# A change to a kernel

A Trainium2 kernel in Tile for eight cores. Each change is traced through the code before it is run; then its result is given, and at the end why.

## The inputs

From the reference program:

~~~python
kernel_name = 'mk_sandwich_d1_jaxref_r2_dba93c'
_drawn_inputs = setup_float32
def setup_float32(seed: int=0):
    np.random.seed(seed)
    _w = jnp.asarray
    def _L0_attn_setup():
        import math
        import jax, jax.numpy as jnp
        import numpy as np
        B, S, D, H = (2, 1024, 512, 16)
        HD = D // H
        key = jax.random.key(0)
        k1, k2, k3 = jax.random.split(key, 3)
        h = jax.random.normal(k1, (B, S, D), dtype=jnp.float32)
        Wqvk = jax.random.normal(k2, (D, 3 * D), dtype=jnp.float32) * (1.0 / math.sqrt(D))
        Wo = jax.random.normal(k3, (D, D), dtype=jnp.float32) * (1.0 / math.sqrt(D))
        return {'h': h, 'Wqvk': Wqvk, 'Wo': Wo}
    _L0_attn_in = _L0_attn_setup()
    def _L0_ffn_setup():
        import jax, jax.numpy as jnp
        import numpy as np
        B, S, D_MODEL, D_FF = (4, 1024, 512, 2048)
        def _quantum_transform(hidden, theta, w_real, w_imag):
            imag = w_imag * jnp.sin(theta + hidden * 0.1)
            quantum_phase = jnp.cos(theta) * w_real + jnp.sin(theta) * w_imag
            return hidden + quantum_phase * imag * 0.1
        key = jax.random.key(0)
        ks = jax.random.split(key, 8)
        return {'x': jax.random.normal(ks[0], (B, S, D_MODEL), dtype=jnp.float32), 'W1': jax.random.normal(ks[1], (D_MODEL, D_FF), dtype=jnp.float32) * (1.0 / np.sqrt(D_MODEL)), 'b1': jnp.zeros((D_FF,), dtype=jnp.float32), 'quantum_phases': jax.random.normal(ks[2], (D_FF,), dtype=jnp.float32) * (2.0 * np.pi), 'quantum_weights_real': jax.random.normal(ks[3], (D_FF,), dtype=jnp.float32) * 0.1, 'quantum_weights_imag': jax.random.normal(ks[4], (D_FF,), dtype=jnp.float32) * 0.1, 'W2': jax.random.normal(ks[5], (D_FF, D_MODEL), dtype=jnp.float32) * (1.0 / np.sqrt(D_FF)), 'b2': jnp.zeros((D_MODEL,), dtype=jnp.float32)}
    _L0_ffn_in = _L0_ffn_setup()
    _d = {'L0_attn_h': _L0_attn_in['h'], 'L0_attn_Wqvk': _L0_attn_in['Wqvk'], 'L0_attn_Wo': _L0_attn_in['Wo'], 'L0_ffn_W1': _L0_ffn_in['W1'], 'L0_ffn_b1': _L0_ffn_in['b1'], 'L0_ffn_quantum_phases': _L0_ffn_in['quantum_phases'], 'L0_ffn_quantum_weights_real': _L0_ffn_in['quantum_weights_real'], 'L0_ffn_quantum_weights_imag': _L0_ffn_in['quantum_weights_imag'], 'L0_ffn_W2': _L0_ffn_in['W2'], 'L0_ffn_b2': _L0_ffn_in['b2']}
    _x0 = _d['L0_attn_h']
    _d['L0_attn_h'] = jax.random.normal(jax.random.fold_in(jax.random.key(0), 1), (8, 1024, 512), dtype=_x0.dtype)
    del _x0
    return _d
def setup_float32(seed=0):
    import zlib
    import numpy as np
    out = dict(_drawn_inputs(seed))
    spreads = {'L0_ffn_b1': (0.0, 0.1), 'L0_ffn_b2': (0.0, 0.1)}
    factors = {'L0_ffn_quantum_phases': 8.0,
     'L0_ffn_quantum_weights_real': 39.4,
     'L0_ffn_quantum_weights_imag': 8.0}
    for name, (base, spread) in spreads.items():
        noise = np.random.default_rng([zlib.crc32(name.encode()), seed]).standard_normal(out[name].shape)
        drawn = base * np.exp(spread * noise) if base else spread * noise
        out[name] = jnp.asarray(drawn.astype(out[name].dtype))
    for name, factor in factors.items():
        out[name] = (out[name] * factor).astype(out[name].dtype)
    return out
def setup_inputs():
    return {k: jnp.asarray(v).astype(jnp.bfloat16) for k, v in setup_float32(0).items()}
~~~

## The kernel

This version passes the check below.

~~~python
import math
import concourse.bass as bass
import concourse.tile as tile
from concourse import mybir
from concourse.kernels.custom_comms.operand import get_peer_info
from concourse.libnrt import PhysicalAddress, logical_to_physical_core_id
BF = mybir.dt.bfloat16
F32 = mybir.dt.float32
F16 = mybir.dt.float16
ACT = mybir.ActivationFunctionType
ALU = mybir.AluOpType
S, D, H, HD, FF = 1024, 512, 16, 32, 2048
NT = S // 128
NK = D // 128
NF = FF // 128
EPS = 1e-5
SCALE = 1.0 / math.sqrt(D)
TWO_PI = 6.283185
I32, I16 = mybir.dt.int32, mybir.dt.int16
TURN = 65536.0
LIMIT = 60.0
NORM_DELAY = 8000
def input_shard_spec():
    return {"L0_attn_h": (("core_a", "core_b", "hbm"), None, None)}
def kernel(tc, ins, outs):
    nc = tc.nc
    out = outs[0]
    x_d = ins["L0_attn_h"]
    with (
        tc.sbuf_pool(name="const", bufs=1) as cp,
        tc.sbuf_pool(name="act", bufs=1) as ap,
        tc.sbuf_pool(name="work", bufs=2) as wp,
        tc.sbuf_pool(name="small", bufs=6) as sp,
        tc.psum_pool(name="ps", bufs=1) as pp,
    ):
        E = mybir.EngineType
        x = ap.tile([128, NT, D], BF, name="x")
        xv = x_d[0].rearrange("(t p) d -> p t d", p=128)
        wq, wv, wk = (cp.tile([128, NK, D], BF, name=n) for n in ("wq", "wv", "wk"))
        wqv = ins["L0_attn_Wqvk"].rearrange("(k p) n -> p k n", p=128)
        wo = cp.tile([128, NK, D], BF, name="wo")
        w1 = cp.tile([128, NK, FF], BF, name="w1")
        w2 = cp.tile([128, NF, D], BF, name="w2")
        vecs = cp.tile([64, 128], BF, name="vecs")
        b2 = cp.tile([128, D], BF, name="b2")
        for t in range(4):
            (nc.sync, nc.scalar)[t % 2].dma_start(out=x[:, t, :], in_=xv[:, t, :])
        nc.sync.dma_start(out=wv[:], in_=wqv[:, :, D : 2 * D])
        nc.scalar.dma_start(out=wk[:], in_=wqv[:, :, 2 * D :])
        nc.sync.dma_start(out=wq[:], in_=wqv[:, :, 0:D])
        nc.sync.dma_start(out=x[:, 4:8, :], in_=xv[:, 4:8, :])
        for i, n in enumerate(
            ("L0_ffn_quantum_phases", "L0_ffn_quantum_weights_real", "L0_ffn_quantum_weights_imag", "L0_ffn_b1")
        ):
            nc.sync.dma_start(out=vecs[16 * i : 16 * i + 16, :], in_=ins[n].rearrange("(t p) -> t p", p=128))
        nc.sync.dma_start(out=wo[:], in_=ins["L0_attn_Wo"].rearrange("(k p) n -> p k n", p=128))
        nc.sync.dma_start(out=w1[:], in_=ins["L0_ffn_W1"].rearrange("(k p) n -> p k n", p=128))
        nc.sync.dma_start(out=w2[:], in_=ins["L0_ffn_W2"].rearrange("(k p) n -> p k n", p=128))
        nc.sync.dma_start(out=b2[:], in_=ins["L0_ffn_b2"][:].partition_broadcast(128))
        ident = cp.tile([128, 128], BF, name="ident")
        nc.vector.memset(ident[:], 1.0)
        nc.gpsimd.affine_select(
            out=ident[:], in_=ident[:], pattern=[[-1, 128]], compare_op=ALU.is_equal, fill=0.0, base=0, channel_multiplier=1
        )
        epst = cp.tile([128, 1], F32, name="epst")
        nc.vector.memset(epst[:], EPS)
        mhalf = cp.tile([128, 1], F32, name="mhalf")
        nc.vector.memset(mhalf[:], -0.5)
        v = ap.tile([128, NT, H, HD + 1], BF, name="v")
        nc.gpsimd.memset(v[:, :, :, HD : HD + 1], 1.0)
        x1 = mine = ap.tile([128, NT, D], BF, name="x1")
        o = ap.tile([128, NT, D], BF, name="o")
        warm = o[:, 0, :]
        nc.vector.memset(warm, 1.0)
        def mm_tile(dt=F32):
            t = pp.tile([128, 512], dt, name="mm", tag="mm", bufs=2)
            return t
        def low_half(i32):
            return i32.bitcast(I16).rearrange("p (n two) -> p n two", two=2)[:, :, 0]
        vt = cp.tile([128, 64], F32, name="vt")
        turns = cp.tile([128, 2, 16], F32, name="turns")
        amp = cp.tile([128, 16], F32, name="amp")
        ph, wr, wi, b1 = (vt[:, 16 * i : 16 * i + 16] for i in range(4))
        def consts():
            vt_ps = mm_tile(BF)
            nc.tensor.transpose(vt_ps[:, :64], vecs[:], ident[:64, :64])
            nc.vector.tensor_copy(vt[:], vt_ps[:, :64])
            for c in range(2):
                nc.vector.tensor_scalar(turns[:, c, :], ph, TURN / (2 * math.pi), c * TURN / 4, ALU.mult, ALU.add)
        def amplitudes():
            sc_i = cp.tile([128, 2, 16], I32, name="sc_i")
            nc.vector.tensor_copy(sc_i[:], turns[:])
            sc = cp.tile([128, 2, 16], F32, name="sc")
            sin = nc.scalar.activation(
                sc[:],
                low_half(sc_i[:].rearrange("p a b -> p (a b)")).rearrange("p (a b) -> p a b", a=2),
                ACT.Sin,
                scale=TWO_PI / TURN,
            )
            chain("sin", sin)
            tmp = cp.tile([128, 16], F32, name="tmp")
            nc.vector.tensor_mul(amp[:], sc[:, 1, :], wr)
            nc.vector.tensor_mul(tmp[:], sc[:, 0, :], wi)
            nc.vector.tensor_add(amp[:], amp[:], tmp[:])
            nc.vector.tensor_mul(amp[:], amp[:], wi)
            nc.vector.tensor_scalar(amp[:], amp[:], 0.1, None, ALU.mult)
        fill = []
        clock = [0.0]
        credit = [0.0]
        def add(cost, fn, label=None):
            fill.append((0.0, cost, fn, label))
        def put(delay, cost, fn):
            fill.insert(0, (clock[0] + delay, cost, fn, None))
        def do(item):
            fill.remove(item)
            item[2]()
            clock[0] += item[1]
        def run(budget):
            credit[0] += budget
            while credit[0] > 0:
                item = next((f for f in fill if f[0] <= clock[0]), None)
                if item is None:
                    credit[0] = 0.0
                elif credit[0] > 0.5 * item[1]:
                    do(item)
                    credit[0] -= item[1]
                else:
                    break
        def finish():
            while fill:
                do(next((f for f in fill if f[0] <= clock[0]), fill[0]))
        def need(label):
            for item in [f for f in fill if f[3] == label]:
                do(item)
        def moments(src):
            st = sp.tile([128, 6], F32, name="st")
            nc.vector.bn_stats(st[:], src)
            mv = sp.tile([128, 2], F32, name="mv")
            nc.vector.bn_aggr(mv[:], st[:])
            return mv
        def stats(src):
            mv = moments(src)
            rs = sp.tile([128, 1], F32, name="rs")
            ve = sp.tile([128, 1], F32, name="ve")
            nc.gpsimd.tensor_scalar(ve[:], mv[:, 1:2], EPS, None, ALU.add)
            nc.gpsimd.tensor_tensor(rs[:], ve[:], mhalf[:], ALU.pow)
            return mv, rs
        def stats_sqrt(src):
            mv = moments(src)
            rs = sp.tile([128, 1], F32, name="rs")
            chain("sqrt", nc.scalar.activation(rs[:], mv[:, 1:2], ACT.Sqrt, bias=epst[:]))
            nc.vector.reciprocal(rs[:], rs[:])
            return mv, rs
        def normed(src, mv, rs, name, on_act=False):
            xn = wp.tile([128, D], BF, name=name, tag=name, bufs=2 if name == "yn" else 4)
            if on_act:
                nm = sp.tile([128, 1], F32, name="nm")
                nc.gpsimd.tensor_scalar(nm[:], mv[:, 0:1], rs[:], -1.0, ALU.mult, ALU.mult)
                nc.scalar.activation(xn[:], src, ACT.Identity, bias=nm[:], scale=rs[:])
            else:
                nc.vector.tensor_scalar(xn[:], src, mv[:, 0:1], rs[:], ALU.subtract, ALU.mult)
            return xn
        def transp(src, dst, on_act=False):
            ps = mm_tile(BF)
            for k in range(NK):
                nc.tensor.transpose(ps[:, k * 128 : k * 128 + 128], src[:, k * 128 : k * 128 + 128], ident[:])
            (nc.scalar.copy if on_act else nc.vector.tensor_copy)(dst, ps[:].rearrange("p (k n) -> p k n", k=NK))
        def matmuls(pairs, evac, label=None):
            def group():
                ps = mm_tile()
                for n, (lhsT, rhs) in enumerate(pairs):
                    nc.tensor.matmul(
                        ps[:], lhsT() if callable(lhsT) else lhsT, rhs, start=n == 0, stop=n == len(pairs) - 1
                    )
                evac(ps)
            add(265 * len(pairs), group, label)
        xnT = [ap.tile([128, NK, 512], BF, name=f"xnT{g}", tag=f"xnT{g}", bufs=1) for g in range(2)]
        qT = ap.tile([128, 4, S], BF, name="qT", tag="wide0", bufs=1)
        kT = ap.tile([128, 4, S], BF, name="kT", tag="wide1", bufs=1)
        def ln1(g):
            out = []
            for t in range(4):
                src = x[:, g * 4 + t, :]
                xn = normed(src, *(stats if g else stats_sqrt)(src), "xa")
                out.append(lambda xn=xn, t=t: transp(xn, xnT[g][:, :, t * 128 : t * 128 + 128], g == 0))
            return out
        def proj_qk(g, hg):
            c = hg * 128
            for w, dst in ((wk, kT), (wq, qT)):
                matmuls(
                    [(w[:, k, c : c + 128], xnT[g][:, k, :]) for k in range(NK)],
                    lambda ps, dst=dst: (nc.scalar.copy if g == 0 and hg == 0 else nc.vector.tensor_copy)(
                        dst[:, hg, g * 512 : g * 512 + 512], ps[:]
                    ),
                    f"qk{g}{hg}",
                )
        def proj_v(g, t):
            matmuls(
                [(xnT[g][:, k, t * 128 : t * 128 + 128], wv[:, k, :]) for k in range(NK)],
                lambda ps: nc.scalar.copy(v[:, g * 4 + t, :, 0:HD], ps[:].rearrange("p (h e) -> p h e", h=H)),
                f"v{g * 4 + t}",
            )
        prev = {}
        def chain(kind, inst):
            if prev.get("kind", kind) != kind:
                prev["wall"] = prev["last"]
            if "wall" in prev:
                tc.add_manual_dep(
                    inst.ins,
                    prev["wall"].ins.name,
                    mybir.DependencyInfo(mybir.DependencyClass.NoSync, mybir.DependencyReason.DATA),
                    reason="few table switches",
                )
            prev["kind"], prev["last"] = kind, inst
        def scores(unit):
            n = len(unit)
            pt = wp.tile([128, 4, 512], BF, name="pt", tag="pt", bufs=6)
            pss = [pp.tile([128, 2, 512], F32, name="scp", tag="scp", bufs=3) for _ in range(2)]
            for c, (i, hg, tb) in enumerate(unit):
                for j in range(4):
                    nc.tensor.matmul(
                        pss[j // 2][:, j % 2, c * 128 : c * 128 + 128],
                        kT[32 * j : 32 * j + 32, hg, tb * 128 : tb * 128 + 128],
                        qT[32 * j : 32 * j + 32, hg, i * 128 : i * 128 + 128],
                        start=True,
                        stop=True,
                    )
            for half in range(2):
                ex = nc.scalar.activation(
                    pt[:, 2 * half : 2 * half + 2, : n * 128], pss[half][:, :, : n * 128], ACT.Exp, scale=SCALE
                )
                chain("exp", ex)
            for c, (i, hg, tb) in enumerate(unit):
                if i == tb:
                    dg = pt[:, :, c * 128 : c * 128 + 128]
                    nc.gpsimd.affine_select(
                        out=dg, in_=dg, pattern=[[0, 4], [1, 128]], compare_op=ALU.is_ge, fill=0.0, base=0, channel_multiplier=-1
                    )
            return pt
        rcs = cp.tile([128, NT, H], F32, name="rcs")
        def attn_out(part, where):
            po = mm_tile()
            m = len(part)
            for n, (i, hg) in enumerate(part):
                for j in range(4):
                    for tb in range(i + 1):
                        pt, c = where[i, hg, tb]
                        nc.tensor.matmul(
                            po[:, n * 132 + j * 33 : n * 132 + j * 33 + 33],
                            pt[:, j, c * 128 : c * 128 + 128],
                            v[:, tb, hg * 4 + j, :],
                            start=tb == 0,
                            stop=tb == i,
                        )
            pv = po[:, : m * 132].rearrange("p (n h e) -> p n h e", n=m, h=4)
            i, hg = part[0]
            if m == 1 or part[1][1] == hg:
                rc = rcs[:, i : i + m, hg * 4 : hg * 4 + 4]
            else:
                rc = rcs[:, i, hg * 4 : (hg + m) * 4].rearrange("p (n h) -> p n h", n=m)
            nc.vector.reciprocal(rc, pv[:, :, :, HD])
            if m == 1 or part[1][1] == hg:
                dst = o[:, i : i + m, hg * 128 : hg * 128 + 128].rearrange("p n (h e) -> p n h e", h=4)
            else:
                dst = o[:, i, hg * 128 : (hg + m) * 128].rearrange("p (n h e) -> p n h e", n=m, h=4)
            nc.vector.tensor_mul(dst, pv[:, :, :, 0:HD], rc.unsqueeze(3).broadcast_to([128, m, 4, HD]))
        def attention(triples, needs, budget, after):
            where = {}
            late = []
            count = {}
            units = [triples[u : u + 4] for u in range(0, len(triples), 4)]
            for u in range(len(units) + 2):
                for unit in units[u : u + 2]:
                    for tr in unit:
                        needs(*tr)
                if u < len(units):
                    pt = scores(units[u])
                    clock[0] += 1060
                    for c, tr in enumerate(units[u]):
                        where[tr] = (pt, c)
                    late.append([(i, hg) for i, hg, tb in units[u] if i == tb])
                for i, hg in [p for ps in late[:2] for p in ps] if u >= 1 else []:
                    need(f"v{i}")
                if u >= 2:
                    done = late.pop(0)
                    while done:
                        m = 1
                        if len(done) > 1 and (done[1][0] == done[0][0]) != (done[1][1] == done[0][1]):
                            m = 2
                        part, done = done[:m], done[m:]
                        attn_out(part, where)
                        for i, _ in part:
                            clock[0] += 4 * (i + 1) * 28
                            count[i] = count.get(i, 0) + 1
                            if count[i] == 4:
                                after(i)
                clock[0] = max(clock[0], u * 1810)
                run(budget(u))
        ok = cp.tile([128, 2, NT * H], BF, name="ok")
        def range_check():
            flat = rcs[:].rearrange("p a b -> p (a b)")
            nc.vector.tensor_scalar(ok[:, 0, :], flat, math.exp(-LIMIT), None, ALU.is_ge)
            nc.vector.tensor_scalar(ok[:, 1, :], flat, math.exp(LIMIT), None, ALU.is_le)
            nc.vector.tensor_tensor(ok[:, 0, :], ok[:, 0, :], ok[:, 1, :], ALU.mult)
        def range_flag():
            ps = mm_tile()
            nc.tensor.matmul(ps[0:1, :128], v[:, 0, 0, HD : HD + 1], ok[:, 0, :], start=True, stop=True)
            least = cp.tile([1, 1], F32, name="least")
            nc.vector.tensor_reduce(out=least[:], in_=ps[0:1, :128], axis=mybir.AxisListType.X, op=ALU.min)
            flag = cp.tile([1, 1], I32, name="flag")
            nc.vector.tensor_scalar(flag[:], least[:], 127.5, None, ALU.is_lt)
            return flag
        def exact():
            work = [wp.tile([128, 4, 512], BF, name="pt", tag="pt", bufs=6) for _ in range(2)]
            p, pT = (work[0][:, 2 * n : 2 * n + 2, :].rearrange("p a b -> p (a b)") for n in range(2))
            future = work[1][:].rearrange("p a b -> p (a b)")[:, : 15 * 128]
            slow_q = work[1][:].rearrange("p a b -> p (a b)")[:, 15 * 128 :]
            ks = slow_k[:]
            nc.gpsimd.memset(future, -3e38)
            nc.gpsimd.affine_select(
                out=future,
                in_=future,
                pattern=[[1, 15 * 128]],
                compare_op=ALU.is_gt,
                fill=0.0,
                base=-896,
                channel_multiplier=-1,
            )
            sc = pp.tile([128, 2, 512], F32, name="scp", tag="scp", bufs=3)
            po = mm_tile()
            flat = sc[:].rearrange("p a b -> p (a b)")
            pw = po[:].bitcast(BF)
            with tc.For_i(0, NT) as i, tc.For_i(0, 4) as hg:
                nc.vector.tensor_copy(
                    slow_q, qT[:, bass.ds(hg, 1), bass.ds(i * 128, 128)].rearrange("p a b -> p (a b)")
                )
                nc.vector.tensor_copy(ks, kT[:, bass.ds(hg, 1), :].rearrange("p a b -> p (a b)"))
                for j in range(4):
                    rows = slice(32 * j, 32 * j + 32)
                    for g in range(2):
                        nc.tensor.matmul(
                            sc[:, g, :], slow_q[rows, :], ks[rows, g * 512 : g * 512 + 512], start=True, stop=False
                        )
                        nc.tensor.matmul(
                            sc[:, g, :], ident[:], future[:, bass.ds(i * -128 + 896 + g * 512, 512)], start=False, stop=True
                        )
                    mx = sp.tile([128, 1], F32, name="mx", tag="mx", bufs=1)
                    nc.vector.reduce_max(out=mx[:], in_=flat, axis=mybir.AxisListType.X)
                    nc.vector.tensor_scalar(mx[:], mx[:], -SCALE, None, ALU.mult)
                    nc.scalar.activation(p, flat, ACT.Exp, bias=mx[:], scale=SCALE)
                    for tb in range(NT):
                        nc.tensor.transpose(pw[:, tb * 128 : tb * 128 + 128], p[:, tb * 128 : tb * 128 + 128], ident[:])
                    nc.vector.tensor_copy(pT, pw)
                    for tb in range(NT):
                        vv = v[:, tb, bass.ds(hg * 4 + j, 1), :].rearrange("p a b -> p (a b)")
                        nc.tensor.matmul(
                            po[:, : HD + 1], pT[:, tb * 128 : tb * 128 + 128], vv, start=tb == 0, stop=tb == NT - 1
                        )
                    rc = sp.tile([128, 1], F32, name="rce", tag="rce", bufs=1)
                    nc.vector.reciprocal(rc[:], po[:, HD : HD + 1])
                    nc.vector.tensor_scalar(
                        o[:, bass.ds(i, 1), bass.ds(hg * 128 + j * 32, 32)].rearrange("p a b -> p (a b)"),
                        po[:, :HD],
                        rc[:],
                        None,
                        ALU.mult,
                    )
            turned = sc[:, 0, :].bitcast(BF)[:, :512]
            oT, y, yn = p[:, :512], p[:, 512:], pT[:, :512]
            quarters = "p (k n) -> p k n"
            def flip(src, dst):
                for k in range(NK):
                    nc.tensor.transpose(turned[:, k * 128 : k * 128 + 128], src[:, k * 128 : k * 128 + 128], ident[:])
                nc.vector.tensor_copy(dst, turned.rearrange(quarters, k=NK))
            for g in range(2):
                with tc.For_i(0, 4) as t:
                    row = lambda a, at: a[:, bass.ds(at, 1), :].rearrange("p a b -> p (a b)")
                    flip(row(o, t + 4 * g), oT.rearrange(quarters, k=NK))
                    for k in range(NK):
                        nc.tensor.matmul(
                            sc[:, 1, :], oT[:, k * 128 : k * 128 + 128], wo[:, k, :], start=k == 0, stop=k == NK - 1
                        )
                    nc.vector.tensor_copy(y, sc[:, 1, :])
                    mv, rs = stats(y)
                    nc.vector.tensor_scalar(yn, y, mv[:, 0:1], rs[:], ALU.subtract, ALU.mult)
                    nc.vector.tensor_add(row(x1, t + 4 * g), yn, row(x, t + 4 * g))
                    nc.vector.tensor_copy(y, row(x1, t + 4 * g))
                    mv, rs = stats(y)
                    nc.vector.tensor_scalar(yn, y, mv[:, 0:1], rs[:], ALU.subtract, ALU.mult)
                    nc.vector.tensor_copy(row(xn, t), yn)
                    if g == 0:
                        flip(yn, x1nT[0][:, :, bass.ds(t * 128, 128)])
            for c in range(2):
                with tc.For_i(0, 8) as f:
                    for k in range(NK):
                        nc.tensor.matmul(
                            sc[:, 1, :],
                            w1[:, k, bass.ds(f * 128 + c * 1024, 128)],
                            x1nT[0][:, k, :],
                            start=k == 0,
                            stop=k == NK - 1,
                        )
                    ff = bass.ds(f + 8 * c, 1)
                    dst = wide[0][c][:, bass.ds(f, 1), :].rearrange("p a b -> p (a b)")
                    nc.vector.tensor_scalar(dst, sc[:, 1, :], b1[:, ff], None, ALU.add)
                    nc.vector.tensor_scalar(
                        rr[:, ff, :].rearrange("p a b -> p (a b)"),
                        dst,
                        0.1 * TURN / (2 * math.pi),
                        turns[:, 0, ff],
                        ALU.mult,
                        ALU.add,
                    )
        slow_k = cp.tile([128, S], BF, name="slow_k")
        def guard(flag):
            reg = nc.values_load(flag[:], min_val=0, max_val=1)
            with tc.If(reg != 0, preferred_fallthrough_block=False):
                exact()
        x1nT = [ap.tile([128, NK, 512], BF, name=f"x1nT{g}", tag=f"xnT{2 - g}", bufs=1) for g in range(2)]
        xn = cp.tile([128, 4, D], BF, name="xn")
        def turn2(i):
            transp(xn[:, i % 4, :], x1nT[i // 4][:, :, (i % 4) * 128 : (i % 4) * 128 + 128], i >= 4)
            turns_done.append(i)
            if len(turns_done) == 4:
                for f in range(NF):
                    ffn1(0, f)
        turns_done = []
        def post_attn(i):
            turned = []
            def tr():
                turned.append(wp.tile([128, NK, 128], BF, name="oT", tag="oT", bufs=3))
                transp(o[:, i, :], turned[0][:], i == 7)
                put(1500, 1060, mm)
            def mm():
                ps = mm_tile()
                for k in range(NK):
                    nc.tensor.matmul(ps[:], turned[0][:, k, :], wo[:, k, :], start=k == 0, stop=k == NK - 1)
                y = wp.tile([128, D], BF, name="y")
                (nc.scalar.copy if i == 7 else nc.vector.tensor_copy)(y[:], ps[:])
                yn = normed(y[:], *stats(y[:]), "yn")
                (nc.vector if i == 7 else nc.gpsimd).tensor_add(x1[:, i, :], yn[:], x[:, i, :])
                mv, rs = stats(x1[:, i, :])
                nc.vector.tensor_scalar(xn[:, i % 4, :], x1[:, i, :], mv[:, 0:1], rs[:], ALU.subtract, ALU.mult)
                if i < 4:
                    put(NORM_DELAY, 280, lambda: turn2(i))
            put(1000, 280, tr)
        wide = [
            [ap.tile([128, 8, 512], BF, name=f"hb{g}_{c}", tag=f"wide{c + 2 - 2 * g}", bufs=1) for c in range(2)]
            for g in range(2)
        ]
        hb = [[wide[g][f // 8][:, f % 8, :] for f in range(NF)] for g in range(2)]
        rr = ap.tile([128, NF, 512], I32, name="rr")
        def ffn1(g, f):
            def evac(ps):
                if f < 12 if g == 0 else f % 4 == 3:
                    nc.vector.tensor_scalar(hb[g][f], ps[:], b1[:, f : f + 1], None, ALU.add)
                else:
                    nc.scalar.activation(hb[g][f], ps[:], ACT.Identity, bias=b1[:, f : f + 1])
                nc.gpsimd.tensor_scalar(
                    rr[:, f, :], hb[g][f], 0.1 * TURN / (2 * math.pi), turns[:, 0, f : f + 1], ALU.mult, ALU.add
                )
            matmuls([(w1[:, k, f * 128 : f * 128 + 128], x1nT[g][:, k, :]) for k in range(NK)], evac, f"ffn1{g}{f // 8}")
        def ffn_act(g, f):
            s = wp.tile([128, 512], BF, name="s", tag="s", bufs=3)
            sin = nc.scalar.activation(s[:], low_half(rr[:, f, :]), ACT.Sin, scale=TWO_PI / TURN)
            chain("sin", sin)
            nc.vector.tensor_scalar(s[:], s[:], amp[:, f : f + 1], None, ALU.mult)
            nc.vector.tensor_add(hb[g][f], s[:], hb[g][f])
            nc.vector.tensor_scalar(hb[g][f], hb[g][f], 0.0, None, ALU.max)
        acc = {}
        def ffn2(i, f0, f1):
            g, t = divmod(i, 4)
            if f0 == 0:
                acc[i] = mm_tile() if i == 3 else pp.tile([128, 512], F32, name="acc", tag="scp", bufs=3)
            ps = acc[i][:]
            for f in range(f0, f1):
                nc.tensor.matmul(
                    ps, hb[g][f][:, t * 128 : t * 128 + 128], w2[:, f, :], start=f == 0, stop=f == NF - 1
                )
            if f1 == NF:
                y = wp.tile([128, D], BF, name="y")
                nc.vector.tensor_add(y[:], ps, b2[:])
                yn = normed(y[:], *(stats_sqrt if i >= 4 else stats)(y[:]), "yn")
                nc.vector.tensor_add(mine[:, i, :], yn[:], x1[:, i, :])
                gather(i)
        every = [nc.dram_tensor(f"every{i}", [8, 128, D], BF) for i in range(NT)]
        ov = out.rearrange("b (t p) d -> p b t d", p=128)
        def gather(i):
            for arm in tc.SwitchCoreId([E.Pool, E.SP], n=512):
                rank = arm.logical % 8
                base = arm.logical - rank
                def pa_of(r):
                    return PhysicalAddress.from_phys(logical_to_physical_core_id(base + r, arm.node_id_4), node_id=arm.node_id_4)
                root = pa_of(0)
                if rank == 0:
                    if i == 0:
                        cc.wait_entry_barrier(synchronizes=[])
                    nc.sync.dma_start(out=ov[:, 0, i, :], in_=mine[:, i, :])
                    inc = sum(get_peer_info(pa_of(r), root).peer_dma_mask.bit_count() for r in range(1, 8))
                    cc.wait_inc(cc.sems[i], inc, acquire=[every[i][:]])
                    nc.sync.dma_start(
                        out=out[1:8, i * 128 : i * 128 + 128, :].rearrange("b t d -> b (t d)"),
                        in_=every[i][1:8].rearrange("b t d -> b (t d)"),
                    )
                else:
                    info = get_peer_info(arm.pa, root)
                    cc.remote_dma(
                        every[i][rank],
                        mine[:, i, :],
                        remote_sem=cc.sems[i],
                        pid=root.pnc,
                        routing_id=root.rid,
                        dma_engine_mask=info.peer_dma_mask,
                    )
        with (
            tc.collective(replica_groups=[list(range(8))], shared_outs=[e[:] for e in every], sems=NT) as cc,
            tc.manual_schedule(engines={E.PE}),
        ):
            ps = mm_tile()
            for _ in range(9):
                nc.tensor.matmul(ps[:], warm[:, :128], warm, start=True, stop=True)
            turn = ln1(0)
            turn[0]()
            for t in range(4):
                if t < 3:
                    turn[t + 1]()
                proj_v(0, t)
                finish()
            proj_qk(0, 0)
            finish()
            junk = sp.tile([128, 1], F32, name="junk", tag="mx", bufs=1)
            chain("exp", nc.scalar.activation(junk[:], epst[:], ACT.Exp))
            turn = ln1(1)
            with tc.block(schedule_with_timeline_sim=True):
                proj_qk(0, 1)
                for fn in turn:
                    add(280, fn)
                proj_qk(0, 2)
                proj_qk(0, 3)
                add(60, consts)
                for hg in range(4):
                    proj_qk(1, hg)
                for t in range(4):
                    proj_v(1, t)
                def needs(i, hg, tb):
                    need(f"qk{i // 4}{hg}")
                    need(f"qk{tb // 4}{hg}")
                triples = [(i, hg, tb) for p in (0, 2, 4) for hg in range(4) for i in (p, p + 1) for tb in range(i + 1)]
                triples += [(i, hg, tb) for i in (6, 7) for hg in range(4) for tb in range(i + 1)]
                attention(triples, needs, lambda u: 950, lambda i: post_attn(i) if i < 7 else None)
                range_check()
                run(1100)
                flag = range_flag()
                run(3000)
                guard(flag)
                post_attn(7)
                finish()
                amplitudes()
                for f in range(NF):
                    ffn_act(0, f)
            for f in range(0, NF, 4):
                for i in range(4):
                    ffn2(i, f, f + 4)
                    if f == 8 and i < 3:
                        turn2(4 + i)
                    if f == 12 and i == 0:
                        turn2(7)
            for f in range(NF):
                ffn1(1, f)
            finish()
            for f in range(NF):
                ffn_act(1, f)
            for i in range(4, 8):
                ffn2(i, 0, NF)
~~~

## The check

Each version is built for the chip and then run in the instruction-level simulator with its race detector on. The run must end, and the outputs must be finite and agree with the reference within bounds. A version can fail by a data race, a semaphore race, a deadlock, NaN or inf, wrong values, a read of memory that it has not written, or a refusal by the build. The simulator fills memory that was never written with NaN and refuses most reads of bytes that still belong to an earlier tile. Tile gives a tile its slot at its first write; tiles of one tag take their slots in the order in which the code first writes them, while other ready work may be reordered; a deadlock over slots is found when the kernel is built. The race detector takes semaphore waits and drains, with what follows from them, as order. Queue order serves between TensorE's matmuls and transposes, except in the row-tile case below; on another engine it does not order a compute instruction's write after an earlier compute instruction's read, whatever the distance. It also counts as data races, when nothing orders them, two engines on one PSUM bank and 32-partition quadrant, reads included; two matmuls from different row tiles of one tiling mode into one bank and quadrant; and two Pool instructions in which different Q7 cores both read or both write the same 16 partitions, the cores being counted from each operand's start partition. A wait on an engine's compute instruction covers its earlier compute instructions. Most reads of SBUF or PSUM bytes last written under another tensor's name are refused, padding included.

## Change 1, to the kernel above

~~~diff
--- before.py
+++ after.py
@@ -109,8 +109,8 @@
         credit = [0.0]
         def add(cost, fn, label=None):
             fill.append((0.0, cost, fn, label))
-        def put(delay, cost, fn):
-            fill.insert(0, (clock[0] + delay, cost, fn, None))
+        def put(delay, cost, fn, label=None):
+            fill.insert(0, (clock[0] + delay, cost, fn, label))
         def do(item):
             fill.remove(item)
             item[2]()
@@ -130,8 +130,11 @@
             while fill:
                 do(next((f for f in fill if f[0] <= clock[0]), fill[0]))
         def need(label):
+            if label[:3] == "qk1" or label in ("v4", "v5", "v6", "v7"):
+                need("turn")
             for item in [f for f in fill if f[3] == label]:
                 do(item)
+                credit[0] = max(credit[0] - item[1], -1200)
         def moments(src):
             st = sp.tile([128, 6], F32, name="st")
             nc.vector.bn_stats(st[:], src)
@@ -165,9 +168,9 @@
             for k in range(NK):
                 nc.tensor.transpose(ps[:, k * 128 : k * 128 + 128], src[:, k * 128 : k * 128 + 128], ident[:])
             (nc.scalar.copy if on_act else nc.vector.tensor_copy)(dst, ps[:].rearrange("p (k n) -> p k n", k=NK))
-        def matmuls(pairs, evac, label=None):
+        def matmuls(pairs, evac, label=None, wide_ps=False):
             def group():
-                ps = mm_tile()
+                ps = pp.tile([128, 512], F32, name="acc", tag="scp", bufs=3) if wide_ps else mm_tile()
                 for n, (lhsT, rhs) in enumerate(pairs):
                     nc.tensor.matmul(
                         ps[:], lhsT() if callable(lhsT) else lhsT, rhs, start=n == 0, stop=n == len(pairs) - 1
@@ -212,24 +215,26 @@
                     reason="few table switches",
                 )
             prev["kind"], prev["last"] = kind, inst
-        def scores(unit):
+        def scores(unit, between):
             n = len(unit)
             pt = wp.tile([128, 4, 512], BF, name="pt", tag="pt", bufs=6)
             pss = [pp.tile([128, 2, 512], F32, name="scp", tag="scp", bufs=3) for _ in range(2)]
-            for c, (i, hg, tb) in enumerate(unit):
-                for j in range(4):
-                    nc.tensor.matmul(
-                        pss[j // 2][:, j % 2, c * 128 : c * 128 + 128],
-                        kT[32 * j : 32 * j + 32, hg, tb * 128 : tb * 128 + 128],
-                        qT[32 * j : 32 * j + 32, hg, i * 128 : i * 128 + 128],
-                        start=True,
-                        stop=True,
-                    )
             for half in range(2):
+                for c, (i, hg, tb) in enumerate(unit):
+                    for j in (2 * half, 2 * half + 1):
+                        nc.tensor.matmul(
+                            pss[half][:, j % 2, c * 128 : c * 128 + 128],
+                            kT[32 * j : 32 * j + 32, hg, tb * 128 : tb * 128 + 128],
+                            qT[32 * j : 32 * j + 32, hg, i * 128 : i * 128 + 128],
+                            start=True,
+                            stop=True,
+                        )
                 ex = nc.scalar.activation(
                     pt[:, 2 * half : 2 * half + 2, : n * 128], pss[half][:, :, : n * 128], ACT.Exp, scale=SCALE
                 )
                 chain("exp", ex)
+                if half == 0:
+                    between()
             for c, (i, hg, tb) in enumerate(unit):
                 if i == tb:
                     dg = pt[:, :, c * 128 : c * 128 + 128]
@@ -274,7 +279,7 @@
                     for tr in unit:
                         needs(*tr)
                 if u < len(units):
-                    pt = scores(units[u])
+                    pt = scores(units[u], lambda: run(budget(u) / 2))
                     clock[0] += 1060
                     for c, tr in enumerate(units[u]):
                         where[tr] = (pt, c)
@@ -295,7 +300,7 @@
                             if count[i] == 4:
                                 after(i)
                 clock[0] = max(clock[0], u * 1810)
-                run(budget(u))
+                run(budget(u) / 2 if u < len(units) else budget(u))
         ok = cp.tile([128, 2, NT * H], BF, name="ok")
         def range_check():
             flat = rcs[:].rearrange("p a b -> p (a b)")
@@ -326,7 +331,7 @@
                 base=-896,
                 channel_multiplier=-1,
             )
-            sc = pp.tile([128, 2, 512], F32, name="scp", tag="scp", bufs=3)
+            sc = acc[0]
             po = mm_tile()
             flat = sc[:].rearrange("p a b -> p (a b)")
             pw = po[:].bitcast(BF)
@@ -411,9 +416,27 @@
                         ALU.mult,
                         ALU.add,
                     )
+                    s = wp.tile([128, 512], BF, name="s", tag="s", bufs=3)
+                    angle = low_half(rr[:, ff, :].rearrange("p a b -> p (a b)"))
+                    nc.scalar.activation(s[:], angle, ACT.Sin, scale=TWO_PI / TURN)
+                    nc.vector.tensor_scalar(s[:], s[:], amp[:, ff], None, ALU.mult)
+                    nc.vector.tensor_add(dst, s[:], dst)
+                    nc.vector.tensor_scalar(dst, dst, 0.0, None, ALU.max)
+            for t in range(4):
+                nc.tensor.matmul(
+                    bank(t), wide[0][0][:, 0, t * 128 : t * 128 + 128], w2[:, 0, :], start=True, stop=False
+                )
+            with tc.For_i(1, 8) as f:
+                for t in range(4):
+                    nc.tensor.matmul(
+                        bank(t),
+                        wide[0][0][:, bass.ds(f, 1), t * 128 : t * 128 + 128].rearrange("p a b -> p (a b)"),
+                        w2[:, bass.ds(f, 1), :].rearrange("p a b -> p (a b)"),
+                        start=False,
+                        stop=False,
+                    )
         slow_k = cp.tile([128, S], BF, name="slow_k")
-        def guard(flag):
-            reg = nc.values_load(flag[:], min_val=0, max_val=1)
+        def guard(reg):
             with tc.If(reg != 0, preferred_fallthrough_block=False):
                 exact()
         x1nT = [ap.tile([128, NK, 512], BF, name=f"x1nT{g}", tag=f"xnT{2 - g}", bufs=1) for g in range(2)]
@@ -432,6 +455,8 @@
                 transp(o[:, i, :], turned[0][:], i == 7)
                 put(1500, 1060, mm)
             def mm():
+                if i >= 4:
+                    need(f"turn{i - 4}")
                 ps = mm_tile()
                 for k in range(NK):
                     nc.tensor.matmul(ps[:], turned[0][:, k, :], wo[:, k, :], start=k == 0, stop=k == NK - 1)
@@ -442,7 +467,7 @@
                 mv, rs = stats(x1[:, i, :])
                 nc.vector.tensor_scalar(xn[:, i % 4, :], x1[:, i, :], mv[:, 0:1], rs[:], ALU.subtract, ALU.mult)
                 if i < 4:
-                    put(NORM_DELAY, 280, lambda: turn2(i))
+                    put(NORM_DELAY, 280, lambda: turn2(i), f"turn{i}")
             put(1000, 280, tr)
         wide = [
             [ap.tile([128, 8, 512], BF, name=f"hb{g}_{c}", tag=f"wide{c + 2 - 2 * g}", bufs=1) for c in range(2)]
@@ -459,7 +484,7 @@
                 nc.gpsimd.tensor_scalar(
                     rr[:, f, :], hb[g][f], 0.1 * TURN / (2 * math.pi), turns[:, 0, f : f + 1], ALU.mult, ALU.add
                 )
-            matmuls([(w1[:, k, f * 128 : f * 128 + 128], x1nT[g][:, k, :]) for k in range(NK)], evac, f"ffn1{g}{f // 8}")
+            matmuls([(w1[:, k, f * 128 : f * 128 + 128], x1nT[g][:, k, :]) for k in range(NK)], evac, f"ffn1{g}{f // 8}", g == 1 and f % 5 > 1)
         def ffn_act(g, f):
             s = wp.tile([128, 512], BF, name="s", tag="s", bufs=3)
             sin = nc.scalar.activation(s[:], low_half(rr[:, f, :]), ACT.Sin, scale=TWO_PI / TURN)
@@ -468,11 +493,13 @@
             nc.vector.tensor_add(hb[g][f], s[:], hb[g][f])
             nc.vector.tensor_scalar(hb[g][f], hb[g][f], 0.0, None, ALU.max)
         acc = {}
+        def bank(i):
+            return acc[i][:] if i == 3 else acc[i][:, 0, :]
         def ffn2(i, f0, f1):
             g, t = divmod(i, 4)
             if f0 == 0:
-                acc[i] = mm_tile() if i == 3 else pp.tile([128, 512], F32, name="acc", tag="scp", bufs=3)
-            ps = acc[i][:]
+                acc[i] = mm_tile() if i == 3 else pp.tile([128, 2, 512], F32, name="acc", tag="scp", bufs=3)
+            ps = bank(i)
             for f in range(f0, f1):
                 nc.tensor.matmul(
                     ps, hb[g][f][:, t * 128 : t * 128 + 128], w2[:, f, :], start=f == 0, stop=f == NF - 1
@@ -534,7 +561,7 @@
             with tc.block(schedule_with_timeline_sim=True):
                 proj_qk(0, 1)
                 for fn in turn:
-                    add(280, fn)
+                    add(280, fn, "turn")
                 proj_qk(0, 2)
                 proj_qk(0, 3)
                 add(60, consts)
@@ -551,14 +578,15 @@
                 range_check()
                 run(1100)
                 flag = range_flag()
-                run(3000)
-                guard(flag)
                 post_attn(7)
                 finish()
+                reg = nc.values_load(flag[:], min_val=0, max_val=1)
                 amplitudes()
                 for f in range(NF):
                     ffn_act(0, f)
             for f in range(0, NF, 4):
+                if f == 8:
+                    guard(reg)
                 for i in range(4):
                     ffn2(i, f, f + 4)
                     if f == 8 and i < 3:
~~~

### Trace

1. The hunks, in order.
- `put` takes a label.
- `need` pulls "turn" items ahead of the `qk1*` and `v4`–`v7` labels, and debits `credit`.
- `matmuls` may take its PSUM from tag `scp`.
- `scores` goes half by half, with `between()` inside. `attention` splits its budget in two.
- `exact` takes `sc = acc[0]` instead of a new `scp` tile. It also redoes Sin, amplitude, relu and the down-projection for f 0..7.
- `guard` receives a loaded register.
- `mm` calls `need(f"turn{i - 4}")`.
- `ffn1` for g=1 uses `scp` when `f % 5 > 1`.
- `bank` is new, and `acc[0..2]` grow to [128,2,512].
- `turn` items are labelled. `values_load` follows `finish()`, and `guard(reg)` moves to f == 8.

2. Helper queue. Can `need` remove an item twice? `need("qk1..")` calls `need("turn")` before it forms its own list. The items in that list are matmul groups or transposes, which call no `need`. `mm` does call `need`, but it is entered from `do`, after its own removal, and both `run` and `finish` pick afresh each trip. "turn" itself starts neither with "qk1" nor with v4..v7, so there is no recursion.

3. Can credit starve `mm(i-4)` until after `mm(i)`? There are 144 triples, hence 36 units. Tile i=0 has its last head group at triple 9 (unit 2), so `post_attn(0)` comes at u=4 and `mm(0)` is ready about 2500 later. Credit is floored at -1200 and gains 950 per unit, and `put` inserts at the front of `fill`. So `mm(0)` is issued near u=6 to 10. `mm(4)` cannot be ready before about u=22, since i=4 ends in unit 19. `turn0`, due 8000 later, falls near u=11, and if it is late `need("turn0")` issues it before `xn[:, 0, :]` is overwritten. For i=7, `turn3` gets the same treatment. The new line closes that hazard.

4. `scores`. Per half, j is 0,1 and then 2,3. The destination is `pss[half][:, j % 2, ...]`, so each bank still receives a single row tile: j=0 to bank 0 and j=1 to bank 1 of the first tile, j=2 and j=3 to those of the second. First writes run pss[0], then fill work, then pss[1]. Does the fill work take `scp` in between? Items present during attention are qk, v, transposes, `consts`, `mm` and `ffn1(0,f)`. `wide_ps` is `g == 1 and ...`, false for all of them. So the `scp` order is a0,a1,b0,b1 over 3 slots, and each new tile waits for the exp of the tile three earlier. That exp depends only on earlier PE work, so no cycle forms. `pt` is first written by the half-0 exp, and the affine select still follows both halves.

5. Does a matmul issued by `between()` read something not yet written? `needs` ran for units u and u+1 before `scores`. Apart from weights and `ident`, the matmuls and transposes of fill items read `xnT`, `x1nT`, `o`, `oT`, `xn` or `vecs`, all written by code already traced or queued ahead of them. `turn` items stand ahead of `proj_qk(1, ..)` in `fill`, and `need` now enforces that as well.

6. PSUM totals: `mm` has 2 bufs of one bank and `scp` 3 bufs of two banks, 8 banks in all, unchanged. At f == 0 `acc[0..2]` take the three `scp` slots and `acc[3]` one `mm` slot. At the guard, `exact` needs only `po`, the second `mm` slot, and `sc` is `acc[0]` itself. An extra `scp` tile would have found no slot there, and the diff avoids it. `turn2(4..6)` comes after the guard and also needs just one `mm` slot at a time.

7. Open accumulation across the branch. Before the guard each bank holds f = 0..7. If the branch is not taken, `ffn2(i, 8, 12)` issues start=False onto set bits, and no other TensorE write touched those banks, since `acc[0][:, 1, :]` is a different bank. If it is taken, `sc[:, 0, :]` is overwritten by scores and transposes, then `bank(t)` restarts with start=True for f=0, and `For_i(1, 8)` adds f=1..7. Eight terms stand in both cases, and f=8 resumes.

8. State that the branch needs: `qT` and `kT` sit in `wide0` and `wide1`, whose next owners `hb[1]` are first written by `ffn1(1, f)` after the guard. `amp` is written by `amplitudes()` before it. `hb[0][8..15]` is redone by c = 1. `xn` ends with rows 4..7 after g = 1, and `turn2(4)` follows. `x1` rows are rewritten before the first `gather`. Does the attention redo read `x` or `wo` after release? Both remain single-owner tiles, so no.

9. Legality of new operands in `exact`. `amp[:, ff]` mirrors the form of `b1[:, ff]`. `w2[:, bass.ds(f, 1), :]` is a register-offset moving operand and the `wide` slice a register-offset stationary one. Each kind already appears separately (`future`, `w1`). The bitcast of `rr[:, ff, :]` to int16 at a register offset is new: it needs the offset rescaled by two. The printed lines do not show the view code, so a refusal there stays only possible. Element alignment holds, as every even int16 starts a 4-byte word. The two SBUF inputs of `tensor_add(dst, s[:], dst)` both start at partition 0.

10. Does the run take the branch? q and k come from normalized rows and weights scaled by 1/sqrt(D). A score is a 32-term dot product times 1/sqrt(512), about 0.25 in spread. Row sums lie far inside exp(±60), so `flag` is 0. Only the build sees `exact`.

11. The register: `flag` is written before `post_attn(7)`, the load comes after `finish()`, and the `If` is outside `tc.block`. `SwitchCoreId` already runs control flow outside that block, in `gather`. Nothing between load and `If` rewrites the value in the printed code.

12. Tail. `ffn1(1, f)` takes `scp` for f = 2,3,4,7,8,9,12,13,14. The first waits for `acc[0]`, released by the VectorE add into `y`, whose matmuls precede it on PE. `acc[4..7]` follow these in code order, with `acc[7]` waiting for the add that reads `acc[4]`. Each release depends on earlier PE work. The tiles are read only over the [128,512] just written. The Trainium skill's PSUM page says engines must be kept apart by bank and quadrant, and these slots occupy distinct banks.

13. Weighing: no certain fault appears. The riskiest new access is the restart of open accumulators after `exact` reuses `acc[0]`, closed by the branch not being taken. Residual doubt is a builder refusal over the register-offset bitcast or the register living past the block. The forecast is a pass.

Verdict before the run: it passes the check (chance of passing: 77 in 100).

### Result

The version passed the check.

## Why change 1 passed

A near version read memory that it had not written, or went out of bounds:

~~~text
concourse.bass_interp.WorkerFailure: Worker process crashed during simulation: 1 (exit code 1), 2 (exit code 1), 3 (exit code 1), 4 (exit code 1), 5 (exit code 1), 6 (exit code 1), 7 (exit code 1), 8 (exit code 1)
Worker 1 raised RuntimeError: Attempt to read data for sbuf tensor xnT1_150 (id: 25) accessed memory that's partially uninitialized
(The other workers' errors are in this exception's `raised`, and on stderr.)
~~~

From that version to this one:

~~~diff
--- before.py
+++ after.py
@@ -110,6 +110,6 @@
         def add(cost, fn, label=None):
             fill.append((0.0, cost, fn, label))
-        def put(delay, cost, fn):
-            fill.insert(0, (clock[0] + delay, cost, fn, None))
+        def put(delay, cost, fn, label=None):
+            fill.insert(0, (clock[0] + delay, cost, fn, label))
         def do(item):
             fill.remove(item)
@@ -131,7 +131,9 @@
                 do(next((f for f in fill if f[0] <= clock[0]), fill[0]))
         def need(label):
+            if label[:3] == "qk1" or label in ("v4", "v5", "v6", "v7"):
+                need("turn")
             for item in [f for f in fill if f[3] == label]:
                 do(item)
-                credit[0] -= item[1]
+                credit[0] = max(credit[0] - item[1], -1200)
         def moments(src):
             st = sp.tile([128, 6], F32, name="st")
@@ -454,4 +456,6 @@
                 put(1500, 1060, mm)
             def mm():
+                if i >= 4:
+                    need(f"turn{i - 4}")
                 ps = mm_tile()
                 for k in range(NK):
@@ -464,5 +468,5 @@
                 nc.vector.tensor_scalar(xn[:, i % 4, :], x1[:, i, :], mv[:, 0:1], rs[:], ALU.subtract, ALU.mult)
                 if i < 4:
-                    put(NORM_DELAY, 280, lambda: turn2(i))
+                    put(NORM_DELAY, 280, lambda: turn2(i), f"turn{i}")
             put(1000, 280, tr)
         wide = [
@@ -558,5 +562,5 @@
                 proj_qk(0, 1)
                 for fn in turn:
-                    add(280, fn)
+                    add(280, fn, "turn")
                 proj_qk(0, 2)
                 proj_qk(0, 3)
~~~

The easiest place to break was the order of `xnT1`'s writers and readers. `ln1(1)`'s transposes wait in `fill`, and `need` picks items by label, so a `qk1` or `v4` group can be issued ahead of them.

The first triple with i = 4 has index 40. It opens unit 10, whose needs run at u = 9. In the near version every pulled item was debited without a floor: `qk01`, `qk02` and `qk03` are six groups of 4 × 265 = 1060, or 6360 against 950 per unit. `run` therefore issued nothing before u = 6. Counted through the printed code, by u = 9 it had issued two `tr` items, one `mm` and only one of the four transposes, which `add(280, fn)` queued unlabelled. Three were still pending when `need("qk10")` issued its matmuls, which read all 512 columns. The message names `xnT1_150` as partially uninitialized, but not which reader; by this count the first is a `qk10` group.

Here `need("turn")` runs before any label starting with "qk1" or equal to v4 to v7, and `add(280, fn, "turn")` lets it find those items. The floor -1200 limits the lag. The original kernel debited nothing in `need`, which let `run` reach the transposes earlier.

The rule is the message's: bytes must be written before they are read. The code's issue order decides it.

On a chip. No chip run of this version is shown, and a pass in the simulator leaves that open.

The trace in hindsight. The forecast was right. Step 5, with step 2, closes the real risk: "`need` now enforces that as well". Recounted: 12 + 28 + 44 + 28 + 32 = 144 triples and 36 units; i = 4 ends at index 77, in unit 19; f % 5 > 1 gives nine values of f. Step 1's "for f 0..7" holds only for the down-projection: the new Sin, amplitude and relu lines run for all sixteen f, as step 8 takes them.

Step 3's "near u=6 to 10" and "near u=11" are estimates. Step 13 ranks the accumulator restart as riskiest, whereas the near run shows the risk was the `xnT1` order. The result settles the doubts over a builder refusal of the register-offset bitcast and over the register used past the block. The values computed by `exact` stay not run, if the flag is 0 as step 10 reckons.

To carry over. When a work queue can pull items by label out of order, check that each pulled reader first pulls the writers of its buffer. Check this above all when a credit debit makes the ordinary drain slower.
